# A change to a kernel

A Trainium2 kernel in raw Bass. Each change is traced through the code before it is run; then its result is given, and at the end why.

## The inputs

From the reference program:

~~~python
kernel_name = 'mk_conv_preact_d2_conv_nchw32_f63137'
_drawn_inputs = setup_inputs
def setup_inputs(seed: int = 0):
    np.random.seed(seed)
    _w = jnp.asarray
    def _rec_inputs():
        import jax
        import jax.numpy as jnp
        _gk = jax.random.key(seed)
        x = 7.22e-05 + 1 * jax.random.normal(jax.random.fold_in(_gk, 1), (4, 32, 256, 256), jnp.float32)
        return x
    x = _rec_inputs()
    def _L0_conv_setup():
        import jax, jax.numpy as jnp
        import numpy as np
        PI = np.pi
        EPS_A = 0.0001
        def _frft_1d(x, a):
            a = jnp.clip(a, EPS_A, 2.0 - EPS_A)
            N = x.shape[-1]
            x = jnp.fft.ifftshift(x, axes=-1)
            alpha = a * PI / 2.0
            tan_a2 = jnp.tan(a * PI / 4.0)
            sin_a = jnp.sin(alpha)
            n = jnp.arange(N, dtype=jnp.float32) - N // 2
            c1 = jnp.exp(-1j * PI * n ** 2 * tan_a2 / N)
            c2 = jnp.exp(-1j * PI * n ** 2 / (N * sin_a))
            y = jnp.fft.ifft(jnp.fft.fft(x * c1, axis=-1) * c2, axis=-1)
            y = y * c1 / jnp.sqrt(jnp.abs(sin_a) + 1e-12)
            return jnp.fft.fftshift(y, axes=-1)
        def _frft2d(x, ax, ay):
            y = _frft_1d(x, ay)
            y = jnp.swapaxes(_frft_1d(jnp.swapaxes(y, -1, -2), ax), -1, -2)
            return y
        key = jax.random.key(seed)
        kx, = jax.random.split(key, 1)
        B, C, H, W = (4, 32, 256, 256)
        x = jax.random.normal(kx, (B, C, H, W), dtype=jnp.float32)
        alpha = jnp.float32(0.5)
        w = jnp.zeros((C, 2 * C), dtype=jnp.float32)
        w = w.at[jnp.arange(C), jnp.arange(C)].set(1.0)
        return {'x': x, 'alpha': alpha, 'w': w}
    _L0_conv_all = _L0_conv_setup()
    _L0_conv_in = {k: v for k, v in _L0_conv_all.items() if k in ('alpha', 'w', )}
    del _L0_conv_all
    def _L1_conv_setup():
        import jax, jax.numpy as jnp
        import numpy as np
        key = jax.random.key(seed)
        k1, k2 = jax.random.split(key)
        x = jax.random.normal(k1, (8, 32, 252, 252), dtype=jnp.float32)
        weight = jax.random.normal(k2, (32, 32, 5, 5), dtype=jnp.float32)
        return {'x': x, 'weight': weight}
    _L1_conv_all = _L1_conv_setup()
    _L1_conv_in = {k: v for k, v in _L1_conv_all.items() if k in ('weight', )}
    del _L1_conv_all
    return {
        "x": x,
        "L0_conv_alpha": _L0_conv_in["alpha"],
        "L0_conv_w": _L0_conv_in["w"],
        "L1_conv_weight": _L1_conv_in["weight"],
    }
def setup_inputs(seed=0):
    import zlib
    import numpy as np
    out = dict(_drawn_inputs(seed))
    spreads = {}
    factors = {}
    for name, (base, spread) in spreads.items():
        noise = np.random.default_rng([zlib.crc32(name.encode()), seed]).standard_normal(out[name].shape)
        drawn = base * np.exp(spread * noise) if base else spread * noise
        out[name] = jnp.asarray(drawn.astype(out[name].dtype))
    for name, factor in factors.items():
        out[name] = (out[name] * factor).astype(out[name].dtype)
    return out
~~~

## The kernel

This version passes the check below. Parts that the changes do not touch are left out, as marked.

~~~python
from contextlib import ExitStack
import numpy as np
import concourse.bass as bass
from concourse import mybir
P = 128
F32 = mybir.dt.float32
F16 = mybir.dt.float16
I32 = mybir.dt.int32
ALU = mybir.AluOpType
ACT = mybir.ActivationFunctionType
AX_X = mybir.AxisListType.X
PI = float(np.float32(np.pi))
PI_LOW = float(np.pi - np.float64(np.float32(np.pi)))
HALF_PI = float(np.float32(np.pi / 2))
HALF_PI_LOW = float(np.pi / 2 - np.float64(np.float32(np.pi / 2)))
TWO_PI_A = 6.28125
TWO_PI_B = float(np.float32(2 * np.pi - TWO_PI_A))
TWO_PI_C = float(np.float32(2 * np.pi - TWO_PI_A - np.float64(np.float32(2 * np.pi - TWO_PI_A))))
ROUND = 12582912.0
X_SCALE = 64.0
G_SCALE = 4096.0
W_SCALE = 128.0
EPS = 1e-5
def frft_conv_kernel(nc, x, alpha, grid_sq, dft_cos, dft_sin, mix_w, conv_w, tap, quad_mean, out, x1_dram):
    B, C, H, W = x.shape
    Q = P // C
    NPAIR = C // 2
    NB = H // P
    EW, OW = W // 2 + 1, W // 2 - 1
    NBLK = H // Q + 1
    NUNIT = NBLK // 2 + 1
    HALF = NUNIT // 2
    ROWS = (HALF * 2 * Q, HALF * 2 * Q + Q)
    RMAX = ROWS[1]
    EXT = H + 4
    WP = W + 4
    KT = 5
    NOUT = H // Q // 2
    AHEAD = 3
    LINKS1 = 10
    LINKS2 = 15
    CB = 5
    assert P == Q * C and NB == 2 and NBLK == 65 and NUNIT == 33 and NOUT == 2 * HALF
    with ExitStack() as ctx:
        def sb(name, shape, dt=F32):
            return ctx.enter_context(nc.sbuf_tensor(name, shape, dt))
        psum = ctx.enter_context(nc.psum_tensor("psum", [P, 8, 512], F32))
        arena = sb("arena", [P, 8 * RMAX * C // 2])
        Zflat = arena[:, :].bitcast(F16).rearrange("p (l n) -> p l n", l=8)
        Z = arena[:, :].bitcast(F16).rearrange("p (t k r c) -> p t k r c", t=2, k=4, c=C)
# ... lines 51 to 73 left out
        sq = sb("sq", [P, 2, 2, 2, W])
# ... lines 75 to 91 left out
        names = """primed consts_in first_in0 first_in1 parts_done gcol_hi gcol_lo gcol_ready setup_p setup_v setup_a setup_mm g_ready mid_in link raw_in0 raw_in1 norm_own norm_done raw_n raw_hi raw_lo
            s1_mm s1_free z_hi zmid_in s2_mm y_free odd_done sq_done sum_done r_done d_done rec_done u_done at_done
            sgn_done ang_done mix_mm x1_done st2_done res_in0 res_in1 res_in2 res_in3 x1_out0 x1_out1 x1_out2 x1_out3
            st_in0 st_in1 st1_done st1_v st1_p st1_a gn2_v gn2_p gn2_a w_in w_ready link1 link2
            xc_in xc_more_in xc_pad xc_n xc_extra xc_dif xc_hi xc_lo cv_mm cv_part cv_free cv_out0 cv_out1""".split()
        S = {n: ctx.enter_context(nc.semaphore(n)) for n in names}
# ... lines 98 to 108 left out
        def rows_of(s, n):
            return psum[:, 2 * s:2 * s + 2, :].rearrange("p j (i r) -> p (j i) r", i=2)[:, :, 0:n]
        PRIME = {"raw_n": 2, "raw_lo": 2, "s1_free": 4, "y_free": 2, "cv_free": 2, "cv_part": 2, "cv_out0": 64, "cv_out1": 64,
                 "st1_done": 2, "xc_lo": 1, "w_ready": 1, "x1_out0": 16, "x1_out1": 16, "x1_out2": 16, "x1_out3": 16}
        def wait(eng, name, n):
            eng.wait_ge(S[name], n + PRIME.get(name, 0))
        class Pair:
            def __init__(self, p, j, c, k):
                self.p, self.j, self.c, self.k = p, j, c, k
        def walk(eng, step, n, start, ahead):
            for u, pair in ((0, Pair(0, 0, 0, 0)), (1, None), (2, Pair(1, 1, 0, 0))):
                start(u)
                step(u, u, pair)
            with eng.Fori(0, 3) as i:
                for q in range(4):
                    step(4 * i + (q + 3), (q + 3) % 4,
                         Pair(4 * i + (q + 2), q % 2, 2 * i + (1 + q // 2), (1 + q // 2) % 2))
            for u in range(15, n + 3):
                ahead(u - 15)
                step(u, u % 4, {HALF - 1: Pair(HALF - 2, 0, HALF // 2 - 1, 1), HALF + 1: Pair(HALF - 1, 1, HALF // 2 - 1, 1)}.get(u))
        class Half:
            def __init__(self, b, h, conv, stats):
                self.b, self.h, self.conv, self.stats = b, h, conv, stats
                self.n = HALF + h
                self.first = b * NUNIT + HALF * h
                self.pairs = (b * 2 + h) * NPAIR
                self.chans = (b * 2 + h) * C
                self.rows = ROWS[h]
            def has(self, v):
                return not isinstance(v, int) or 0 <= v < self.n
            def blocks(self, v):
                return 1 if isinstance(v, int) and v == HALF else 2
            def next_chunk(self, pair, j):
                if pair is None or not self.conv or pair.j != j or (self.h and isinstance(pair.c, int) and pair.c == HALF // 2 - 1):
                    return None
                return pair.c + (HALF // 2 * self.h + 1)
            def ended(self, u, pair):
                if not self.conv:
                    return None
                if pair is not None and pair.j == 0 and not (isinstance(u, int) and u == 0):
                    return pair.c + (HALF // 2 * self.h - 1)
                return HALF // 2 * self.h + HALF // 2 - 1 if isinstance(u, int) and u == HALF + 2 else None
            def stat(self, u):
                p = u - 3
                if not self.stats or self.h or (isinstance(p, int) and not 0 <= p < HALF):
                    return None
                return p
        def batches(eng, half, last_conv):
            def batch(b, conv, stats):
                half(Half(b, 0, conv, stats))
                half(Half(b, 1, conv, stats))
            batch(0, False, True)
            with eng.Fori(1, B - 1) as b:
                batch(b, True, True)
            batch(B - 1, True, False)
            last_conv()
        def after(hf):
            if hf.h == 0:
                return Half(hf.b, 1, hf.conv, hf.stats)
            return Half(hf.b + 1, 0, True, True) if hf.stats else None
        GCOL = ((0, 0, EW), (3 * EW, 1, OW))
        def gcol_part(j):
            base, first, n = GCOL[j]
            part = parts[:, j, :].rearrange("p (i n) -> p i n", i=2)[:, :, first:first + n]
            return (part, *(Gcol[:, t, base + n:base + 3 * n].rearrange("p (i n) -> p i n", i=2) for t in range(2)))
        def minus_im(j):
            base, _, n = GCOL[j]
            return [Gcol[:, t, base:base + n] for t in range(2)]
        def four_channels(k):
            return trf[:, 2 * k:2 * k + 2].rearrange("p s b i w -> p (s b) (i w)")
        block = ctx.enter_context(nc.Block())
        @block.sync
        def _(sp):
# ... lines 182 to 189 left out
            def load_stats(b, p):
                wait(sp, "st1_done", b * C + 2 * p)
                for k in range(2):
                    sp.dma_start(stat_in[:, k, :], x_stat[bass.ds(b, 1), :, bass.ds(2 * p + k, 1), :]
                                 .rearrange("b p c n -> (b p) (c n)")).then_inc(st_in[k], 16)
            def load_raw(hf, g, k, free=False):
                if not free:
                    wait(sp, "raw_n", hf.pairs + g - 1)
                sp.dma_start(raw[:, k, :, :, :], x_rows[bass.ds(hf.b, 1), :, bass.ds(2 * g, 2), :, :]
                             .rearrange("b p c k w -> (b p) c k w")).then_inc(raw_in[k], 16)
# ... lines 200 to 206 left out
            for r, (t, im) in enumerate(((0, 0), (0, 0), (1, 0), (0, 1), (0, 1), (1, 1))):
                first = neg_mid[0:1, t, :] if im else Grow[0:1, t, 1, 0, 1:1 + EW]
                second = Grow[0:1, t, 1, 0 if im else 1, 1:1 + EW]
                sp.dma_start(Gmid[r:r + 1, 0:EW], first).then_inc(S["mid_in"], 16)
                sp.dma_start(Gmid[r:r + 1, EW:2 * EW], second).then_inc(S["mid_in"], 16)
            def load_res(hf, u, s):
                b, h = hf.b, hf.h
                per = 9 if s == 0 else 8
                wait(sp, f"x1_out{s}", b * (16 * per) + 64 * h + 4 * (u - s))
                for q in range(Q):
# ... lines 217 to 219 left out
                    elif isinstance(u, int) and u == HALF:
                        r = [H - 1, H - 2, H - 3, 2][q]
                        rows = x[bass.ds(b, 1), :, r:r + 1, :]
                    else:
                        rows = x[bass.ds(b, 1), :, bass.ds(row, 2, step=4), :]
                    sp.dma_start(res[C * q:C * q + C, s, 0:hf.blocks(u), :], rows.rearrange("b c r w -> (b c) r w"))\
                      .then_inc(res_in[s], 16)
            def load_chunk(cb, e, buf=x1t, ring=1):
                wait(sp, "xc_lo", cb * HALF + e + (1 - ring))
                sp.dma_start(buf[:, 0:CB, 1:1 + W], x1_dram[bass.ds(cb, 1), :, bass.ds(4 * e, CB), :]
                             .rearrange("b p j w -> (b p) j w")).then_inc(S["xc_in" if buf is x1t else "xc_more_in"], 16)
            def store_out(cb, c, k):
                wait(sp, "cv_free", cb * NOUT + 2 * c + (k + 1))
                for q in range(Q):
                    sp.dma_start(out[bass.ds(cb, 1), :, bass.ds(16 * c + (4 * k + q), 2, step=8), :]
                                 .rearrange("b c r w -> (b c) r w"), outs[C * q:C * q + C, k, :, :])\
                      .then_inc(cv_out[k], 16)
            def load_weights(cb):
                sp.wait_ge(S["u_done"], (cb + 1) * NUNIT)
                sp.dma_start(convw_raw[:, 0:2], conv_w).then_inc(S["w_in"], 16)
            def start_conv(cb):
                for s in range(4):
                    wait(sp, f"x1_out{s}", (cb + 1) * (16 * (9 if s == 0 else 8)))
                load_chunk(cb, 0)
            def pre(hf):
                load_raw(hf, 1, 1)
                load_raw(hf, 0, 0, free=True)
            def ahead(hf, k):
                if hf and k in (1, 2):
                    load_raw(hf, k + 1, k - 1)
            def half(hf):
# ... lines 251 to 263 left out
                def step(u, s, pair):
                    e = hf.next_chunk(pair, 0)
                    if e is not None:
                        load_chunk(b - 1, e)
                    if hf.stat(u) is not None:
                        load_stats(b + 1, u - 3)
                    if hf.has(u - 1) and not (isinstance(u, int) and u == 1):
                        load_res(hf, u - 1, (s + 3) % 4)
                    if hf.has(u - 3):
                        v, t, m = u - 3, (s + 1) % 4, hf.blocks(u - 3)
                        sp.wait_ge(S["x1_done"], hf.first + v + 1)
                        sp.dma_start(x1_dram[bass.ds(b, 1), :, bass.ds(2 * v + 2 * HALF * hf.h, m), :]
                                     .rearrange("b p j w -> (b p) j w"), res[:, t, 0:m, :]).then_inc(x1_out[t], 16)
                    c = hf.ended(u, pair)
                    if c is not None:
                        for k in range(2):
                            store_out(b - 1, c, k)
# ... lines 281 to 302 left out
        def _(pool):
# ... lines 304 to 309 left out
            for j in range(2):
                part, hi, lo = gcol_part(j)
                ins = nc.gpsimd.tensor_tensor(lo, part, hi, ALU.subtract)
            ins.then_inc(S["gcol_lo"], 1)
            def pair_lo(hf, g, k):
                pool.wait_ge(S["raw_hi"], hf.pairs + g + 1)
                nc.gpsimd.tensor_tensor(split[:, k, 1], fold[:, k % 2], split[:, k, 0], ALU.subtract)\
                    .then_inc(S["raw_lo"], 1)
            def ahead(hf, k):
                if hf and k < 2:
                    pair_lo(hf, k, k)
            def chunk_differences(cb, e, buf=x1t):
                pool.wait_ge(S["xc_n"], cb * HALF + e + 1)
                nc.gpsimd.tensor_tensor(buf[:, 5, :], buf[:, 2, :], buf[:, 3, :], ALU.subtract)\
                    .then_inc(S["xc_extra"], 1)
                nc.gpsimd.tensor_tensor(buf[:, 0, :], buf[:, 0, :], buf[:, 1, :], ALU.subtract)
                pool.wait_ge(S["xc_extra"], cb * HALF + e + 1)
                nc.gpsimd.tensor_tensor(buf[:, 2:5:2, :], buf[:, 2:5:2, :], buf[:, 1:4:2, :], ALU.subtract)\
                    .then_inc(S["xc_dif"], 1)
            def chunk_lo(cb, e, k, buf=x1t):
                pool.wait_ge(S["xc_hi"], cb * HALF + e + 1)
                nc.gpsimd.tensor_tensor(conv_in[:, k, 1], buf[:, :, :], conv_in[:, k, 0], ALU.subtract)\
                    .then_inc(S["xc_lo"], 1)
            def half(hf):
# ... lines 334 to 341 left out
                def step(u, s, pair):
                    if hf.has(u):
                        n = hf.blocks(u)
                        pool.wait_ge(S["sq_done"], hf.first + u + 1)
                        nc.gpsimd.tensor_tensor(sq[:, s % 2, 0, 0:n], sq[:, s % 2, 0, 0:n], sq[:, s % 2, 1, 0:n], ALU.add)\
                            .then_inc(S["sum_done"], 1)
                    if hf.has(u - 1):
                        v, t, m = u - 1, (s + 3) % 4, hf.blocks(u - 1)
                        pool.wait_ge(S["rec_done"], hf.first + v + 1)
                        nc.gpsimd.tensor_tensor(ang[:, t, 0:m], trf[:, t, 0:m, 0, :], sq[:, t % 2, 0, 0:m], ALU.mult)\
                            .then_inc(S["u_done"], 1)
                    if hf.has(u):
                        pool.wait_ge(S["r_done"], hf.first + u + 1)
                        nc.gpsimd.tensor_tensor(sq[:, s % 2, 0, 0:n], sq[:, s % 2, 1, 0:n], mag[:, s, 0:n], ALU.add)\
                            .then_inc(S["d_done"], 1)
                    e = hf.next_chunk(pair, 0)
                    if e is not None:
                        chunk_differences(hf.b - 1, e)
                    e = hf.next_chunk(pair, 1)
                    if e is not None:
                        chunk_lo(hf.b - 1, e, 1 - pair.k)
                walk(pool, step, hf.n, lambda k: None, lambda k: ahead(after(hf), k))
            def last():
                chunk_differences(B - 1, 0)
                chunk_lo(B - 1, 0, 0)
                chunk_differences(B - 1, 1, x1t_more)
                with pool.Fori(0, HALF // 2 - 1) as i:
                    chunk_lo(B - 1, 2 * i + 1, 1, x1t_more)
                    chunk_differences(B - 1, 2 * i + 2, x1t)
                    chunk_lo(B - 1, 2 * i + 2, 0, x1t)
                    chunk_differences(B - 1, 2 * i + 3, x1t_more)
                chunk_lo(B - 1, HALF - 1, 1, x1t_more)
# ... lines 374 to 377 left out
        def _(act):
            A = nc.scalar
            act.wait_ge(S["setup_v"], 1)
            A.activation(grid[:, 0, :], grid[:, 1, :], ACT.Sin).then_inc(S["setup_a"], 1)
            act.wait_ge(S["setup_v"], 2)
            A.activation(grid[:, 1, :], grid[:, 1, :], ACT.Sin).then_inc(S["setup_a"], 1)
            act.wait_ge(S["parts_done"], 1)
            for j in range(2):
                part, hi, lo = gcol_part(j)
                ins = A.copy(hi, part)
            ins.then_inc(S["gcol_hi"], 1)
            act.wait_ge(S["gcol_lo"], 1)
            for j in range(2):
                _, hi, lo = gcol_part(j)
# ... lines 392 to 394 left out
            def root_of_variance1(b):
                act.wait_ge(S["st1_v"], b * 3 + 3)
                A.activation(gn1[:, 3, :], gn1[:, 1, :], ACT.Sqrt).then_inc(S["st1_a"], 1)
            def root_of_variance2(cb):
                act.wait_ge(S["gn2_v"], cb * 4 + 3)
                A.activation(gn2[:, 5:6], gn2[:, 4:5], ACT.Sqrt).then_inc(S["gn2_a"], 1)
            def pair_hi(hf, g, k):
                wait(act, "raw_n", hf.pairs + g + 1)
                A.copy(split[:, k, 0], fold[:, k % 2]).then_inc(S["raw_hi"], 1)
            def normalise(hf, g, k):
                act.wait_ge(S["link1"], (hf.b + 1) * LINKS1)
                act.wait_ge(raw_in[k], (hf.pairs + g) * 8 + (16 - 8 * k))
                A.activation(raw[:, k, 1], raw[:, k, 1], ACT.Identity, bias=gn1[:, 5, bass.ds(g, 1)],
                             scale=gn1[:, 4, bass.ds(g, 1)]).then_inc(S["norm_done"], 1)
            def chunk_hi(cb, e, k, buf=x1t):
                act.wait_ge(S["xc_dif"], cb * HALF + e + 1)
                A.copy(conv_in[:, k, 0], buf[:, :, :]).then_inc(S["xc_hi"], 1)
            def rows_out(cb, c, k):
                act.wait_ge(S["cv_mm"], cb * (3 * HALF) + 3 * c + (2 * k + 1))
                wait(act, f"cv_out{k}", cb * (HALF * 64) + c * 64)
                A.activation(outs[:, k, :, :], psum[:, 5 + 2 * k, :].rearrange("p (j w) -> p j w", j=2),
                             ACT.Identity, bias=gn2[:, 8:9], scale=gn2[:, 9:10]).then_inc(S["cv_part"], 1)
            def ahead(hf, k):
                if hf and k == 0:
                    normalise(hf, 0, 0)
                    normalise(hf, 1, 1)
                    pair_hi(hf, 0, 0)
                if hf and k == 1:
                    pair_hi(hf, 1, 1)
                if hf and k == 2:
                    normalise(hf, 2, 0)
            def half(hf):
                def product_hi(c, s):
                    act.wait_ge(S["s1_mm"], hf.chans + c + 1)
                    A.activation(Z[:, 0, :, 0:hf.rows, bass.ds(c, 1)].rearrange("p k r c -> p k (r c)"),
                                 rows_of(s, hf.rows), ACT.Copy, scale=1.0 / G_SCALE).then_inc(S["z_hi"], 1)
                def pair(g, k):
                    for e in range(2):
                        product_hi(2 * g + e, (2 * k + e) % 4)
                    pair_hi(hf, g + AHEAD, (k + AHEAD) % 4)
                    if not isinstance(g, int) or g + AHEAD + 1 < NPAIR:
                        normalise(hf, g + (AHEAD + 1), (k + AHEAD + 1) % 2)
                pair_hi(hf, 2, 2)
                normalise(hf, 3, 1)
                turns = 1 if hf.h == 0 and hf.conv else 0
                for k in range(4 * turns):
                    pair(k, k)
                if turns:
                    root_of_variance2(hf.b - 1)
                with act.Fori(turns, NPAIR // 4 - 1) as i:
                    for k in range(4):
                        pair(4 * i + k, k)
                pair(NPAIR - 4, 0)
                if hf.h == 0 and hf.conv:
                    chunk_hi(hf.b - 1, 0, 0)
                for c in range(C - 2 * AHEAD, C):
                    product_hi(c, c % 4)
                def angle(u, s):
                    if hf.has(u - 2):
                        v, t, m = u - 2, (s + 2) % 4, hf.blocks(u - 2)
                        act.wait_ge(S["u_done"], hf.first + v + 1)
                        A.activation(ang[:, t, 0:m], ang[:, t, 0:m], ACT.Arctan).then_inc(S["at_done"], 1)
                        A.activation(trf[:, t, 0:m, 1, :], trf[:, t, 0:m, 1, :], ACT.Sign).then_inc(S["sgn_done"], 1)
                def roots(u, s):
                    if hf.has(u):
                        n = hf.blocks(u)
                        wait(act, "y_free", hf.first + u + 1)
                        A.activation(sq[:, s % 2, 0, 0:n], trf[:, s, 0:n, 0, :], ACT.Square)
                        A.activation(sq[:, s % 2, 1, 0:n], trf[:, s, 0:n, 1, :], ACT.Square).then_inc(S["sq_done"], 1)
                        act.wait_ge(S["sum_done"], hf.first + u + 1)
                        A.activation(mag[:, s, 0:n], sq[:, s % 2, 0, 0:n], ACT.Sqrt, bias=tiny[:, 0:1])
                        A.activation(sq[:, s % 2, 1, 0:n], trf[:, s, 0:n, 1, :], ACT.Abs).then_inc(S["r_done"], 1)
                def step(u, s, pair):
                    c = hf.ended(u, pair)
                    if c is not None:
                        rows_out(hf.b - 1, c, 1)
                    if hf.has(u):
                        n = hf.blocks(u)
                        act.wait_ge(S["s2_mm"], hf.first + u + 1)
                        k = 2 * (s % 2)
                        A.copy(odd[:, s % 2, 0:n, :], psum[:, k:k + n, 2 * EW:512])
                        A.copy(trf[:, s, 0:n, :, 0:EW:EW - 1], psum[:, k:k + n, 0:2 * EW]
                               .rearrange("p j (i w) -> p j i w", i=2)[:, :, :, 0:EW:EW - 1]).then_inc(S["odd_done"], 1)
                    angle(u, s)
                    e = hf.next_chunk(pair, 1)
                    if e is not None:
                        chunk_hi(hf.b - 1, e, 1 - pair.k)
                    roots(u, s)
                    if pair is not None and hf.conv and pair.j:
                        rows_out(hf.b - 1, pair.c + HALF // 2 * hf.h, 0)
                def start(k):
                    if k == 2 and hf.h == 1 and hf.stats:
                        root_of_variance1(hf.b + 1)
                walk(act, step, hf.n, start, lambda k: ahead(after(hf), k))
            def last():
                root_of_variance2(B - 1)
                chunk_hi(B - 1, 0, 0)
                with act.Fori(0, HALF // 2 - 1) as i:
                    for k in range(2):
                        chunk_hi(B - 1, 2 * i + (k + 1), 1 - k, (x1t_more, x1t)[k])
                        for e in range(2):
                            rows_out(B - 1, 2 * i + k, e)
                chunk_hi(B - 1, HALF - 1, 1, x1t_more)
                for k in range(4):
                    rows_out(B - 1, HALF - 2 + k // 2, k % 2)
            root_of_variance1(0)
            for k in range(4):
                ahead(Half(0, 0, False, True), k)
            batches(act, half, last)
        @block.vector
        def _(dve):
            V = nc.vector
            chain = [0]
            def link(ins):
                chain[0] += 1
                ins.then_inc(S["link"], 1)
                dve.wait_ge(S["link"], chain[0])
            def first_stats(groups):
                for g in groups:
                    dve.wait_ge(first_in[g % 2], 16 * (g // 2) + 16)
                    for c in range(4):
                        V.bn_stats(bst1[:, 4 * g + c, :], four_channels(g % 2)[:, c, :]).then_inc(S["st1_done"], 1)
            V.memset(ones[:, :], 1.0 / P)
            V.memset(tiny[:, :], 2.0 ** -60)
            dve.wait_ge(S["consts_in"], 16 * 7)
            a = sc[:, 1:2]
            link(V.tensor_scalar(a, sc[:, 0:1], float(np.float32(1e-4)), float(np.float32(2.0 - 1e-4)), ALU.max, ALU.min))
            y, z, acc = ang_s[:, 0, :], ang_s[:, 1, :], ang_s[:, 2, :]
            link(V.tensor_scalar(sc[:, 2:3], a, PI, None, ALU.mult))
            link(V.tensor_scalar(y[:, 0:1], sc[:, 2:3], 0.5, None, ALU.mult))
            link(V.tensor_scalar(y[:, 1:2], sc[:, 2:3], 0.25, None, ALU.mult))
            link(V.tensor_scalar(y[:, 2:3], y[:, 1:2], -1.0, HALF_PI, ALU.mult, ALU.add))
            link(V.tensor_scalar(y[:, 2:3], y[:, 2:3], HALF_PI_LOW, None, ALU.add))
            link(V.tensor_scalar(sc[:, 3:4], y[:, 0:1], -1.0, PI, ALU.mult, ALU.add))
            link(V.tensor_scalar(sc[:, 3:4], sc[:, 3:4], PI_LOW, None, ALU.add))
            link(V.tensor_tensor(y[:, 0:1], y[:, 0:1], sc[:, 3:4], ALU.min))
            link(V.tensor_tensor(z, y, y, ALU.mult))
            fact = [-1 / 6, 1 / 120, -1 / 5040, 1 / 362880, -1 / 39916800, 1 / 6227020800, -1 / 1307674368000]
            link(V.tensor_scalar(acc, z, fact[6], fact[5], ALU.mult, ALU.add))
# ... lines 534 to 553 left out
            link(V.tensor_scalar(kk, kk, ROUND, None, ALU.subtract))
            for part in (TWO_PI_A, TWO_PI_B, TWO_PI_C):
                link(V.scalar_tensor_tensor(th, kk, -part, th, ALU.mult, ALU.add))
            V.tensor_scalar(kk, th, 3.1415925, -3.1415925, ALU.min, ALU.max).then_inc(S["setup_v"], 1)
            dve.wait_ge(S["setup_a"], 1)
# ... lines 559 to 614 left out
            def pair_stats(b, p):
                for k in range(2):
                    dve.wait_ge(st_in[k], (b - 1) * (16 * NPAIR) + 16 * p + 16)
                    V.bn_stats(bst1[:, bass.ds(2 * p + k, 1), :].rearrange("p c s -> p (c s)"), stat_in[:, k, :])\
                        .then_inc(S["st1_done"], 1)
            def link1(ins, b, n):
                ins.then_inc(S["link1"], 1)
                dve.wait_ge(S["link1"], b * LINKS1 + n)
            mean, var, w0, w1 = (gn1[:, n, :] for n in range(4))
            def spread1(b):
                dve.wait_ge(S["st1_done"], (b + 1) * C + PRIME["st1_done"])
                V.memset(gn1[:, 2:4, :], 0.0)
                for g in range(NPAIR):
                    ins = V.bn_aggr(mv1[:, g, :], bst1[:, 2 * g:2 * g + 2, :].rearrange("p c s -> p (c s)"))
                ins.then_inc(S["st1_v"], 1)
            def mean1(b):
                dve.wait_ge(S["st1_p"], b * 2 + 1)
                link1(V.tensor_copy(gn1[:, 0:2, :], sums1.rearrange("p (g s) -> p s g", s=2)), b, 1)
                link1(V.tensor_tensor(w0, mv1[:, :, 0], mean, ALU.subtract), b, 2)
                V.tensor_tensor(w0, w0, w0, ALU.mult).then_inc(S["st1_v"], 1)
# ... lines 635 to 652 left out
            def link2(ins, b, n):
                ins.then_inc(S["link2"], 1)
                dve.wait_ge(S["link2"], b * LINKS2 + n)
            def fold_pair(hf, g, k):
# ... lines 657 to 661 left out
                for c in range(2):
                    dve.wait_ge(S["norm_done" if c else "norm_own"], hf.pairs + g + 1)
                    a = raw[:, k, c]
                    V.tensor_tensor(fold[:, k, 0, c, :, 1:P], a[:, :, 1:P], a[:, :, W - 1:P:-1], ALU.add)
# ... lines 666 to 669 left out
            def ahead(hf, k):
                if hf and k in (0, 1, 3):
                    fold_pair(hf, k - k // 3, (0, 1, None, 0)[k])
            def normalise_x1(cb, e, buf=x1t, loads=None):
                dve.wait_ge(S["xc_in" if buf is x1t else "xc_more_in"], (cb * HALF + e + 1 if loads is None else loads) * 16)
                V.tensor_scalar(buf[:, 0:CB, 1:1 + W], buf[:, 0:CB, 1:1 + W], gn2[:, 11:12], gn2[:, 12:13],
                                ALU.mult, ALU.add).then_inc(S["xc_pad"], 1)
                dve.wait_ge(S["xc_pad"], cb * HALF + e + 1)
                V.tensor_copy(buf[:, 0:CB, 0:1], buf[:, 0:CB, 2:3])
                V.tensor_copy(buf[:, 0:CB, W + 1:W + 2], buf[:, 0:CB, W - 1:W])
                V.tensor_copy(buf[:, 0:CB, W + 2:W + 3], buf[:, 0:CB, W - 2:W - 1])
                V.tensor_copy(buf[:, 0:CB, W + 3:W + 4], buf[:, 0:CB, 3:4]).then_inc(S["xc_n"], 1)
            def add_middle(cb, c):
                dve.wait_ge(S["cv_mm"], cb * (3 * HALF) + 3 * c + 2)
                for k in range(2):
                    wait(dve, "cv_part", cb * NOUT + 2 * c + (k + 1))
                    V.scalar_tensor_tensor(outs[:, k], psum[:, 6, :].rearrange("p (j w) -> p j w", j=2), gn2[:, 9:10],
                                           outs[:, k], ALU.mult, ALU.add).then_inc(S["cv_free"], 1)
            def spread2(b):
                dve.wait_ge(S["st2_done"], (b + 1) * NBLK)
                link2(V.tensor_copy(bst2[0:C, 0, :], bst2[0:C, NBLK - 1, :]), b, 1)
                V.memset(gn2[:, 4:8], 0.0)
                V.bn_aggr(gn2[:, 0:2], bst2[:, 0:NBLK - 1, :].rearrange("p j s -> p (j s)")).then_inc(S["gn2_v"], 1)
            def mean2(b):
                dve.wait_ge(S["gn2_p"], b * 3 + 1)
                link2(V.tensor_copy(gn2[:, 2:4], sums2[:, 0:2]), b, 2)
                link2(V.tensor_tensor(gn2[:, 6:7], gn2[:, 0:1], gn2[:, 2:3], ALU.subtract), b, 3)
                V.tensor_tensor(gn2[:, 7:8], gn2[:, 6:7], gn2[:, 6:7], ALU.mult).then_inc(S["gn2_v"], 1)
            def var2(b):
                dve.wait_ge(S["gn2_p"], b * 3 + 2)
                dve.wait_ge(S["gn2_v"], b * 4 + 2)
                V.scalar_tensor_tensor(gn2[:, 4:5], sums2[:, 2:3], EPS, gn2[:, 3:4], ALU.add, ALU.add)\
                    .then_inc(S["gn2_v"], 1)
# ... lines 703 to 716 left out
            def factor2(b):
                dve.wait_ge(S["gn2_p"], b * 3 + 3)
                link2(V.tensor_scalar(gn2[:, 13:14].bitcast(I32), sums2[:, 3:4].bitcast(I32), 0x7F800000, None,
                                      ALU.bitwise_and), b, 12)
                V.tensor_copy(gn2[:, 8:9], gn2[:, 2:3])
                V.tensor_scalar(gn2[:, 9:10], gn2[:, 13:14], 1.0 / (W_SCALE * X_SCALE), None, ALU.mult)
                link2(V.reciprocal(gn2[:, 14:15], gn2[:, 13:14]), b, 13)
                link2(V.tensor_tensor(convw_raw[:, 2], convw_raw[:, 0], convw_raw[:, 1], ALU.add), b, 14)
                V.tensor_scalar(gn2[:, 14:15], gn2[:, 14:15], W_SCALE, None, ALU.mult).then_inc(S["link2"], 1)
            def weights(b):
                dve.wait_ge(S["link2"], (b + 1) * LINKS2)
                V.tensor_scalar(convw[:, 0], convw_raw[:, :, :, :], gn2[:, 14:15], None, ALU.mult)\
                    .then_inc(S["w_ready"], 1)
                wait(dve, "w_ready", b * 2 + 1)
                V.scalar_tensor_tensor(convw[:, 1], convw_raw[:, :, :, :], gn2[:, 14:15], convw[:, 0],
                                       ALU.mult, ALU.subtract).then_inc(S["w_ready"], 1)
            def half(hf):
                b = hf.b
                def product_lo(c, s):
                    dve.wait_ge(S["z_hi"], hf.chans + c + 1)
                    V.scalar_tensor_tensor(Z[:, 1, :, 0:hf.rows, bass.ds(c, 1)].rearrange("p k r c -> p k (r c)"),
                                           rows_of(s, hf.rows), 1.0 / G_SCALE,
                                           Z[:, 0, :, 0:hf.rows, bass.ds(c, 1)].rearrange("p k r c -> p k (r c)"),
                                           ALU.mult, ALU.subtract).then_inc(S["s1_free"], 1)
                def pair(g, k):
                    fold_pair(hf, g + AHEAD, (k + AHEAD) % 2)
                    for e in range(2):
                        product_lo(2 * g + e, (2 * k + e) % 4)
                parts = {1: mean2, 3: var2, 4: scale2, 5: factor2} if hf.h == 0 and hf.conv else {}
                if parts:
                    spread2(b - 1)
                peeled = 7 if parts else 1
                for g in range(peeled):
                    pair(g, g)
                    if g in parts:
                        parts[g](b - 1)
                with dve.Fori(0, (NPAIR - AHEAD - peeled) // 2) as i:
                    for k in range(2):
                        pair(2 * i + (k + peeled), k + peeled)
                if parts:
                    normalise_x1(b - 1, 0)
                    weights(b - 1)
                for c in range(C - 2 * AHEAD, C):
                    product_lo(c, c % 4)
                def step(u, s, pair):
                    c = hf.ended(u, pair)
                    if c is not None:
                        add_middle(b - 1, c)
                    if hf.has(u):
                        n, k = hf.blocks(u), 2 * (s % 2)
                        dve.wait_ge(S["odd_done"], hf.first + u + 1)
                        ev = psum[:, k:k + n, 0:2 * EW].rearrange("p j (i w) -> p j i w", i=2)[:, :, :, 1:EW - 1]
                        od = odd[:, s % 2, 0:n, :].rearrange("p j (i w) -> p j i w", i=2)
                        V.tensor_tensor(trf[:, s, 0:n, :, 1:EW - 1], ev, od, ALU.add)
                        V.tensor_tensor(trf[:, s, 0:n, :, W - 1:EW - 1:-1], ev, od, ALU.subtract).then_inc(S["y_free"], 1)
                    if hf.has(u - 1):
                        v, t, m = u - 1, (s + 3) % 4, hf.blocks(u - 1)
                        d = sq[:, t % 2, 0, 0:m]
                        dve.wait_ge(S["d_done"], hf.first + v + 1)
                        V.reciprocal(d, d).then_inc(S["rec_done"], 1)
                    if hf.has(u - 2):
                        v, t, m = u - 2, (s + 2) % 4, hf.blocks(u - 2)
                        dve.wait_ge(S["sgn_done"], hf.first + v + 1)
                        V.scalar_tensor_tensor(ang[:, t, 0:m], ang[:, t, 0:m], float(np.pi / 4), trf[:, t, 0:m, 1, :],
                                               ALU.subtract, ALU.mult).then_inc(S["ang_done"], 1)
                    if hf.has(u - 3):
                        v, t, m = u - 3, (s + 1) % 4, hf.blocks(u - 3)
                        per = 9 if t == 0 else 8
                        dve.wait_ge(S["mix_mm"], hf.first + v + 1)
                        if isinstance(v, int):
                            dve.wait_ge(res_in[t], b * (64 * per) + 256 * hf.h + 64 * (v // 4 + 1))
                        else:
                            dve.wait_ge(res_in[t], b * (64 * per) + 256 * hf.h + 16 * v + (64 - 16 * t))
                        V.tensor_tensor(res[:, t, 0:m, :], psum[:, 4, 0:256 * m].rearrange("p (j w) -> p j w", j=m),
                                        res[:, t, 0:m, :], ALU.add).then_inc(S["x1_done"], 1)
                        dve.wait_ge(S["x1_done"], hf.first + v + 1)
                        for e in range(m):
                            V.bn_stats(bst2[:, bass.ds(2 * v + (e + 2 * HALF * hf.h), 1), :].rearrange("p c s -> p (c s)"),
                                       res[:, t, e, :]).then_inc(S["st2_done"], 1)
                    if hf.stat(u) is not None:
                        pair_stats(b + 1, u - 3)
                    e = hf.next_chunk(pair, 0)
                    if e is not None:
                        normalise_x1(b - 1, e)
                def start(k):
                    if hf.h == 1 and hf.stats:
                        (spread1, mean1, scale1)[k](b + 1)
                walk(dve, step, hf.n, start, lambda k: ahead(after(hf), k))
            def last():
                for part in (spread2, mean2, var2, scale2, factor2):
                    part(B - 1)
                normalise_x1(B - 1, 0)
                weights(B - 1)
                normalise_x1(B - 1, 1, x1t_more, 1)
                with dve.Fori(0, HALF // 2 - 1) as i:
                    for e, buf, loads in ((0, x1t, (B - 1) * HALF + i + 2), (1, x1t_more, i + 2)):
                        normalise_x1(B - 1, 2 * i + (e + 2), buf, loads)
                        add_middle(B - 1, 2 * i + e)
                for c in (HALF - 2, HALF - 1):
                    add_middle(B - 1, c)
            for k in range(4):
                ahead(Half(0, 0, False, True), k)
            batches(dve, half, last)
        @block.tensor
        def _(pe):
            T = nc.tensor
            pe.wait_ge(S["g_ready"], 1)
            for j, r, tables in ((0, 0, (0,)), (1, 0, (1,)), (2, 1, (0, 1))):
                terms = [(t, k) for t in tables for k in range(2)]
                for t, k in terms:
                    ins = T.matmul(psum[:, j, :], dft[:, t, k, P * r:P * r + P], kern[:, t, k, :],
                                   start=(t, k) == terms[0], stop=(t, k) == terms[-1])
            ins.then_inc(S["setup_mm"], 1)
            def sum1(b, n):
                pe.wait_ge(S["st1_v"], b * 3 + (n + 1))
                if n == 0:
                    T.matmul(sums1, ones[:, :], mv1[:, :, :].rearrange("p g s -> p (g s)"), start=True, stop=True)\
                        .then_inc(S["st1_p"], 1)
                else:
                    T.matmul(sums1_sq, ones[:, :], gn1[:, 2, :], start=True, stop=True).then_inc(S["st1_p"], 1)
            def sum2(cb, n):
                pe.wait_ge(S["gn2_v"], cb * 4 + (1, 2, 4)[n])
                to, by, of = ((sums2[:, 0:2], quadm, gn2[:, 0:2]), (sums2[:, 2:3], quadm, gn2[:, 7:8]),
                              (sums2[:, 3:4], ones, wmax[:, 1:2]))[n]
                T.matmul(to, by[:, :], of, start=True, stop=True).then_inc(S["gn2_p"], 1)
            def sum2_read(cb, n):
                name, value = (("link2", cb * LINKS2 + 2), ("gn2_v", cb * 4 + 3), ("link2", cb * LINKS2 + 12))[n]
                pe.wait_ge(S[name], value)
            def conv_part(cb, chunk, k, j):
# ... lines 846 to 848 left out
                cut = len(passes) // 2
                for n, mine in ((0, passes), (1, passes[:cut])) if j == 0 else ((1, passes[cut:]), (2, passes)):
                    if n == 0:
                        wait(pe, "cv_part", cb * NOUT + 2 * chunk - 1)
                    if n == 1 and j == 0:
                        wait(pe, "cv_free", cb * NOUT + 2 * chunk)
                    if n == 2:
                        wait(pe, "cv_part", cb * NOUT + 2 * chunk)
                    blocks = (slice(0, 6, 5), slice(1, 4, 2), slice(2, 5, 2))[n]
                    for kx, xt, wt in mine:
                        ins = T.matmul(psum[:, 5 + n, :], convw[:, wt, (0, 2, 1)[n], kx, :],
                                       conv_in[:, k, xt, blocks, 4 - kx:4 - kx + W],
                                       start=(kx, xt, wt) == passes[0], stop=(kx, xt, wt) == passes[-1])
                    if n != 1 or j == 1:
                        ins.then_inc(S["cv_mm"], 1)
            def half(hf):
                b, R = hf.b, hf.rows
                first_row = ROWS[0] * hf.h
                def channel(c, k, e, sums=None):
                    s = (2 * k + e) % 4
                    wait(pe, "s1_free", hf.chans + c - 3)
                    first = not isinstance(hf.first, int) or hf.first > 0
                    if first and s == 0:
                        wait(pe, "y_free", hf.first)
                    if first and s == 2:
                        pe.wait_ge(S["x1_done"], hf.first)
                    if s >= 2 and hf.conv:
                        wait(pe, "cv_free", (b - 1) * NOUT + HALF * hf.h)
                    if sums is not None:
                        sum2(b - 1, sums)
                    for f in range(2):
                        n = 0
                        if f == 1 and sums is not None:
                            sum2_read(b - 1, sums)
                        for kb in range(NB):
                            for xt, gt in ((0, 0), (0, 1), (1, 0)):
                                ins = T.matmul(psum[:, 2 * s + f, :].rearrange("p (i r) -> p i r", i=2)[:, :, 0:R],
                                               split[:, k, xt, f, e, kb, :],
                                               Grow[:, gt, kb, :, first_row:first_row + R], start=n == 0, stop=n == 5)
                                n += 1
                    ins.then_inc(S["s1_mm"], 1)
                pe.wait_ge(S["g_ready"], 2)
                def rows_pair(g, k, sums=None):
                    wait(pe, "raw_lo", hf.pairs + g + 1)
                    for e in range(2):
                        channel(2 * g + e, k, e, None if e else sums)
                turns = 2 if hf.h == 0 and hf.conv else 0
                for g in range(4 * turns):
                    rows_pair(g, g % 4, {3: 0, 5: 1, 7: 2}.get(g))
                with pe.Fori(turns, NPAIR // 4) as i:
                    for k in range(4):
                        rows_pair(4 * i + k, k)
                def transform(u, s, n):
                    if isinstance(u, int) and u == 0:
                        pe.wait_ge(S["gcol_ready"], 1)
                        pe.wait_ge(S["mid_in"], 192)
                        pe.wait_ge(S["zmid_in"], (b * 2 + hf.h + 1) * 96)
                    wait(pe, "y_free", hf.first + u - 1)
                    for j in range(n):
                        cols = bass.ds((2 * u + j) * P, P)
                        for f, base, w, at in ((0, 0, EW, 0), (1, 3 * EW, OW, 2 * EW)):
                            dst = psum[:, 2 * (s % 2) + j, at:at + 2 * w]
                            m = 0
                            for ri in range(2):
                                for zt, gt in ((0, 0), (0, 1), (1, 0)):
                                    c0 = base + (1 - ri) * w
                                    ins = T.matmul(dst, Zflat[:, 4 * zt + 2 * f + ri, cols], Gcol[:, gt, c0:c0 + 2 * w],
                                                   start=m == 0, stop=f == 1 and m == 5)
                                    m += 1
                            if f == 0:
                                ins = T.matmul(dst, Zmid[:, cols], Gmid[:, :], start=False, stop=True)
                    ins.then_inc(S["s2_mm"], 1)
                def mix(u, s, n):
                    pe.wait_ge(S["ang_done"], hf.first + u + 1)
                    if not isinstance(hf.first + u, int) or hf.first + u > 0:
                        pe.wait_ge(S["x1_done"], hf.first + u)
                    dst = psum[:, 4, 0:256 * n]
                    T.matmul(dst, mixw[:, 0, :], mag[:, s, 0:n].rearrange("p j w -> p (j w)"), start=True, stop=False)
                    T.matmul(dst, mixw[:, 1, :], ang[:, s, 0:n].rearrange("p j w -> p (j w)"),
                             start=False, stop=True).then_inc(S["mix_mm"], 1)
                def step(u, s, pair):
                    if isinstance(u, int) and u == 0:
                        wait(pe, "s1_free", hf.chans + C)
                    def part():
                        if pair is not None and hf.conv:
                            conv_part(b - 1, pair.c + HALF // 2 * hf.h, pair.k, pair.j)
                    early = isinstance(u, int) and u in (0, HALF + 1)
                    if early:
                        part()
                    if hf.has(u):
                        transform(u, s, hf.blocks(u))
                    if hf.has(u - 3):
                        mix(u - 3, (s + 1) % 4, hf.blocks(u - 3))
                    if not early:
                        part()
                def start(k):
                    if k and hf.h == 1 and hf.stats:
                        sum1(b + 1, k - 1)
                walk(pe, step, hf.n, start, lambda k: None)
            def last():
                wait(pe, "cv_free", (B - 1) * NOUT)
                for n in range(3):
                    sum2(B - 1, n)
                with pe.Fori(0, HALF // 2) as i:
                    for k in range(2):
                        for j in range(2):
                            conv_part(B - 1, 2 * i + k, k, j)
            for n in range(2):
                sum1(0, n)
            batches(pe, half, last)
def kernel(**inputs):
    import concourse.bacc as bacc
    from concourse.bass_utils import run_bass_kernel_spmd
    f32 = mybir.dt.float32
    x = np.ascontiguousarray(inputs["x"])
    B, C, H, W = x.shape
    Q = P // C
    w0 = np.asarray(inputs["L0_conv_w"])
    w1 = np.asarray(inputs["L1_conv_weight"])
    KT = w1.shape[-1]
    mix_w = np.zeros((P, 2, P), w0.dtype)
    for q in range(Q):
        for part in range(2):
            mix_w[q * C:(q + 1) * C, part, q * C:(q + 1) * C] = w0[:, part * C:(part + 1) * C].T
    conv_w = np.zeros((P, 2, KT, P), w1.dtype)
    tap = np.zeros((P, 2, P), np.float32)
    for q in range(Q):
        for ky in range(KT):
            kb, qi = divmod(q + 4 - ky, Q)
            for kx in range(KT):
                conv_w[qi * C:(qi + 1) * C, kb, kx, q * C:(q + 1) * C] = w1[:, :, ky, kx].T
        kb, qi = divmod(q + 1, Q)
        tap[qi * C:(qi + 1) * C, kb, q * C:(q + 1) * C] = np.eye(C, dtype=np.float32)
    group = (np.arange(P) % C) // 2
    quad_mean = ((group[:, None] == group[None, :]) / (2.0 * Q)).astype(np.float32)
    n = np.arange(W)
    pos = np.minimum(n, W - n).astype(np.float64) ** 2
    frq = (n - W // 2).astype(np.float64) ** 2
    grid_sq = np.concatenate([pos.reshape(2, P).T, frq.reshape(2, P).T, np.tile(pos, (P, 1))], axis=1).astype(np.float32)
    turn = 2 * np.pi * (np.outer(n, n) % W) / W
    arrays = {
        "x": x, "alpha": np.asarray(inputs["L0_conv_alpha"]).reshape(1, 1), "grid_sq": grid_sq,
        "dft_cos": np.cos(turn).astype(np.float32), "dft_sin": np.sin(turn).astype(np.float32),
        "mix_w": mix_w, "conv_w": conv_w, "tap": tap, "quad_mean": quad_mean,
    }
    nc = bacc.Bacc("TRN2", target_bir_lowering=False, num_devices=1)
    args = [nc.dram_tensor(k, a.shape, f32, kind="ExternalInput").ap() for k, a in arrays.items()]
    args.append(nc.dram_tensor("out", x.shape, f32, kind="ExternalOutput").ap())
    args.append(nc.dram_tensor("x1_dram", (B, P, H // Q + 1, W), f32, kind="Internal").ap())
    frft_conv_kernel(nc, *args)
# ... lines 999 to 1001 left out
~~~

## The check

Each version is built for the chip and then run in the instruction-level simulator with its race detector on. The run must end, and the outputs must be finite and agree with the reference within bounds. A version can fail by a data race, a semaphore race, a deadlock, NaN or inf, wrong values, a read of memory that it has not written, or a refusal by the build. The simulator fills memory that was never written with NaN and refuses most reads of bytes that still belong to an earlier tile. The race detector takes semaphore waits and drains, with what follows from them, as order. Queue order serves between TensorE's matmuls and transposes, except in the row-tile case below; on another engine it does not order a compute instruction's write after an earlier compute instruction's read, whatever the distance. It also counts as data races, when nothing orders them, two engines on one PSUM bank and 32-partition quadrant, reads included; two matmuls from different row tiles of one tiling mode into one bank and quadrant; and two Pool instructions in which different Q7 cores both read or both write the same 16 partitions, the cores being counted from each operand's start partition. A wait on an engine's compute instruction covers its earlier compute instructions. Most reads of SBUF or PSUM bytes last written under another tensor's name are refused, padding included.

## Change 1, to the kernel above

~~~diff
--- before.py
+++ after.py
@@ -449,9 +449,9 @@
                     chunk_hi(hf.b - 1, 0, 0)
                 for c in range(C - 2 * AHEAD, C):
                     product_hi(c, c % 4)
-                def angle(u, s):
-                    if hf.has(u - 2):
-                        v, t, m = u - 2, (s + 2) % 4, hf.blocks(u - 2)
+                def angle(v, t):
+                    if hf.has(v):
+                        m = hf.blocks(v)
                         act.wait_ge(S["u_done"], hf.first + v + 1)
                         A.activation(ang[:, t, 0:m], ang[:, t, 0:m], ACT.Arctan).then_inc(S["at_done"], 1)
                         A.activation(trf[:, t, 0:m, 1, :], trf[:, t, 0:m, 1, :], ACT.Sign).then_inc(S["sgn_done"], 1)
@@ -459,6 +459,8 @@
                     if hf.has(u):
                         n = hf.blocks(u)
                         wait(act, "y_free", hf.first + u + 1)
+                        if hf.has(u - 2) and s % 2 == 0:
+                            act.wait_ge(S["u_done"], hf.first + u - 1)
                         A.activation(sq[:, s % 2, 0, 0:n], trf[:, s, 0:n, 0, :], ACT.Square)
                         A.activation(sq[:, s % 2, 1, 0:n], trf[:, s, 0:n, 1, :], ACT.Square).then_inc(S["sq_done"], 1)
                         act.wait_ge(S["sum_done"], hf.first + u + 1)
@@ -475,7 +477,9 @@
                         A.copy(odd[:, s % 2, 0:n, :], psum[:, k:k + n, 2 * EW:512])
                         A.copy(trf[:, s, 0:n, :, 0:EW:EW - 1], psum[:, k:k + n, 0:2 * EW]
                                .rearrange("p j (i w) -> p j i w", i=2)[:, :, :, 0:EW:EW - 1]).then_inc(S["odd_done"], 1)
-                    angle(u, s)
+                    if s % 2:
+                        angle(u - 3, (s + 1) % 4)
+                        angle(u - 2, (s + 2) % 4)
                     e = hf.next_chunk(pair, 1)
                     if e is not None:
                         chunk_hi(hf.b - 1, e, 1 - pair.k)
@@ -774,8 +778,10 @@
                         d = sq[:, t % 2, 0, 0:m]
                         dve.wait_ge(S["d_done"], hf.first + v + 1)
                         V.reciprocal(d, d).then_inc(S["rec_done"], 1)
-                    if hf.has(u - 2):
-                        v, t, m = u - 2, (s + 2) % 4, hf.blocks(u - 2)
+                    for v, t in ((u - 3, (s + 1) % 4), (u - 2, (s + 2) % 4)) if s % 2 else ():
+                        if not hf.has(v):
+                            continue
+                        m = hf.blocks(v)
                         dve.wait_ge(S["sgn_done"], hf.first + v + 1)
                         V.scalar_tensor_tensor(ang[:, t, 0:m], ang[:, t, 0:m], float(np.pi / 4), trf[:, t, 0:m, 1, :],
                                                ALU.subtract, ALU.mult).then_inc(S["ang_done"], 1)
@@ -937,10 +943,10 @@
                         part()
                     if hf.has(u):
                         transform(u, s, hf.blocks(u))
+                    if not early:
+                        part()
                     if hf.has(u - 3):
                         mix(u - 3, (s + 1) % 4, hf.blocks(u - 3))
-                    if not early:
-                        part()
                 def start(k):
                     if k and hf.h == 1 and hf.stats:
                         sum1(b + 1, k - 1)
~~~

### Trace

1. The hunks, in order.
 - Scalar `angle` now takes `(v, t)`. It touches `ang`, `trf[..,1,:]`, `u_done`, `at_done`, `sgn_done`.
 - `roots` gains `act.wait_ge(S["u_done"], hf.first + u - 1)` for even `s`, before the writes to `sq[:, s % 2]`.
 - Scalar `step` calls `angle` for `u-3` and `u-2` on odd `s` only.
 - Vector `step` runs the `ang` product for `u-3` and `u-2` on odd `s` only (`sgn_done`, `ang_done`).
 - Tensor `step` runs `part()` (banks 5 to 7) before `mix` (bank 4).

2. Coverage of blocks. `s` equals `u % 4`, so odd `s` is odd `u`, including inside `Fori`, where `s` is a Python int.
 - h=0, n=16: u=1 gives v=-2,-1, both rejected by `has`. u=3 gives 0,1. u=11 gives 8,9. u=17 gives 14,15, which is the end.
 - h=1, n=17: u=19 gives v=16 with slot (3+1)%4=0=16%4 and `blocks(16)`=1; v=17 is rejected.
 - Each block is handled once and in rising order on both engines, so the counts `hf.first + v + 1` stay exact. In the loop the first symbolic trip has u=3, so `has` returning True for a symbol never admits a negative block.

3. Is `ang` ready when `mix(u-3)` asks for it? At odd u=3, mix(0) needs `ang_done` 1, given in Vector step 3. At u=4, mix(1) needs 2, also given in step 3. At u=18, mix(15) was served at u=17. At u=19, mix(16) is served in Vector step 19, ahead of the `mix_mm` wait in that same step. The counts suffice.

4. `sq` has two slots. Can `Square` of block u overwrite slot u%2 while Pool still multiplies by block u-2? Formerly `angle(u-2)` waited for `u_done` in the same step. On odd u it still does, before `roots`. On even u the new wait is `hf.first + u - 1`, exactly block (u-2)+1; u=4 waits for block 2. That Pool multiply follows `rec_done`, which follows `d_done`, so the earlier readers of `sq[..,1,..]` are covered too. At u=0 and u=1 the preceding half's last `angle` has waited for all of its `u_done`.

5. `trf` has four slots. The Scalar copy of block u writes edge columns of slot u%4, while the Vector product of block u-4 read that slot, now possibly as late as step u-1. Scalar first waits `s2_mm` for u. Tensor issues transform(u) after step u-1, whose mix(u-4) waited `ang_done` for u-4. That product waited `sgn_done`, itself after `u_done`, so Pool's and Scalar's accesses are also behind it.
 - Vector's own write of `trf` at step u comes after its step u-1 wait on `x1_done`, whose increment is issued after that product. The write-after-read is closed by a semaphore, not by queue order.

6. `ang` and `mag`. Pool writes `ang[:, t]` for v after `rec_done` of v, issued in Vector step v+1. Vector step v already waited `mix_mm` for v-3, which covers mix(v-4), the old reader. Scalar writes `mag[:, s]` for u after `y_free` of u, and Vector step u-1 had waited `mix_mm` for u-4. Both reuses are ordered.
 - `Sign` overwrites imaginary parts that `Square` and `Abs` read; `r_done`, then `d_done`, `rec_done` and `u_done` stand between them.

7. `chunk_hi` sits after the place where even steps used to wait. Does it lose an order? It writes `conv_in[:, k, 0]` for chunk c+1, last read by matmuls of chunk c-1. On Scalar, `rows_out(c-1, 1)` in the j=0 step before waited `cv_mm` 3(c-1)+3, which covers both parts of c-1. For the u=17 case, c=7, e=8, the wait came at u=15 for chunk 6. `u_done` was never the line that held it.

8. Tensor reorder: can `part()` wait on something that needs the mix behind it? Take u=5, Pair j=0, c=2.
 - Chunk data: Pool `chunk_lo` for chunk 2 ends Pool step 4. It needs Scalar step 4, Vector's reciprocal in step 4 and the load from SP step 3; none needs mix(2). The opening lines of `conv_part` are left out, so its data wait is not visible; this producer schedule is printed.
 - `cv_part` for c-1: `rows_out(1,0)` at the end of Scalar step 4, needing `u_done` of block 2 from Pool step 3.
 - `cv_free` 2c: `add_middle(1)` at the start of Vector step 5, after step 4, which needs mix(1) in Tensor step 4. It also needs `rows_out(1,1)` at the start of Scalar step 5, whose `cv_out` wait reaches the store in SP step 3, after x1 of block 0.
 - So nothing leads back to mix(2). At u=4, j=1 waits `cv_part` for chunk 0, given at the start of Scalar step 3. At u=15 the shape matches u=5; u=0 and u=17 keep the old order through `early`.

9. The other new pairing: Scalar step u odd waits `u_done` of u-2, from Pool step u-1, which needs Vector's reciprocal in step u-1, ahead of that step's x1. Vector step u-2's x1 needs mix(u-5) from Tensor step u-2. For u=5 that is mix(0), ready since Vector step 3. No cycle. The new even wait at u=16, h=1 asks block 14, Pool step 15, which needs Scalar step 15 only. The `ahead` calls at u=15 to 18 come before each step; Pool's `pair_lo` there needs `pair_hi` from Scalar's same position, reached after step 15.

10. PSUM order. Could `part` at u=3 lean on mix(0)'s wait to protect the sums from `sum1`? The declaration of `sums1` is left out. In the printed order conv already writes bank 5 at u=0 and banks 6 and 7 at u=2, before Vector's third `start` part is tied to Tensor. Transform fills 512 columns of banks 0 to 3. Mix into bank 4 still waits `ang_done` in Vector step 3, after that `start`. Conv banks 5 and 7 are held by `cv_part`, bank 6 by `cv_free`. The Trainium skill's PSUM page counts collisions by bank and quadrant, and mix stays in bank 4, apart from conv.

11. Legality: no operand shape, dtype or buffer changed. Arithmetic is the same, and accumulation flags stay within their own banks, so values do not move.

12. Weighing: no fault found. The riskiest access is the even-step `Square` into `sq`, closed by the added `u_done` wait; next is the blocking `part()` ahead of `mix`, whose waits reach only earlier mixes. The forecast is a pass, with the small remainder on the left-out lines.

Verdict before the run: it passes the check (chance of passing: 90 in 100).

### Result

The version passed the check. It also gave the right result on a Trainium2 chip.

## Why change 1 passed

A near version failed with a data race:

~~~text
RaceCondition: Single-core race (core 0)
WRITE(sq) without proper synchronization with prior op READ(sq) which is Pool instruction #29, but this WRITE is only synchronized with Pool instructions through #28.
Prior Instruction I-3807 :  PL TensorTensor wait:S[rec_done]>=1 out=[dt.float32@ang_set:[[2048, 128], [1, 512]]] in=[dt.float32@trf_set:[[4096, 128], [512, 2], [1, 256]], dt.float32@sq_set:[[2048, 128], [1, 512]]] op=AluOpType.mult  update:S[u_done]++1
Current Instruction I-4982 : ACT Activation wait:S[y_free]>=5 out=[dt.float32@sq_set:[[2048, 128], [1, 512]]] in=[dt.float32@trf_set+2048:[[4096, 128], [512, 2], [1, 256]], 0, 1, 0] func=ActivationFunctionType.Square 
~~~

From that version to this one:

~~~diff
--- before.py
+++ after.py
@@ -460,4 +460,6 @@
                         n = hf.blocks(u)
                         wait(act, "y_free", hf.first + u + 1)
+                        if hf.has(u - 2) and s % 2 == 0:
+                            act.wait_ge(S["u_done"], hf.first + u - 1)
                         A.activation(sq[:, s % 2, 0, 0:n], trf[:, s, 0:n, 0, :], ACT.Square)
                         A.activation(sq[:, s % 2, 1, 0:n], trf[:, s, 0:n, 1, :], ACT.Square).then_inc(S["sq_done"], 1)
~~~

`sq` has two slots, indexed `s % 2`, so `Square` of block u overwrites what Pool's multiply for block u-2 reads as `sq[:, t % 2, 0, 0:m]`. Before the change, `angle(u, s)` ran in every Scalar step before `roots` and waited `u_done` for block u-2, which ordered that reuse. Moving `angle` to odd `s` removes that wait from even steps. The other wait there, `y_free`, does not replace it: Vector's sums for block u come after its reciprocal for block u-2 was issued, but nothing shows that Pool's later multiply has finished.

The near version lacks only `act.wait_ge(S["u_done"], hf.first + u - 1)`. Its message names that pair. `y_free>=5`, less the prime of 2, is `hf.first + u + 1` = 3, so u=2 in the first half. The prior read waits `rec_done>=1` and so multiplies block 0. The write is ordered only through Pool instruction #28; the read is #29. With the added line, u=2 waits `u_done` 1, the increment of that very multiply. Odd steps still wait through `angle(u - 2, (s + 2) % 4)` before `roots`.

The deciding rule is in the message and the stated check: the write needs an order through semaphores after the other engine's read. The near version on a chip: not run.

The trace in hindsight. The forecast was right. Step 4 decided it: it named the slot reuse and the added `u_done` wait, and its counts recompute (u=4 waits for block 2).

Step 9 is false at "which needs Scalar step 15 only": Pool's multiply of block 14 also waits `rec_done`, from Vector's reciprocal in step 15. Its closing words "reached after step 15" are false for the call at u=15: Scalar's `ahead` with k=0 issues that `pair_hi` before its step 15; only the k=1 call, at u=16, comes after it. There is still no cycle.

Step 10 is false at "banks 6 and 7 at u=2": with j=0 `conv_part` also runs `(1, passes[:cut])`, so bank 6 is first written at u=0. The ordering conclusion does not depend on it.

Step 8 rested partly on the left-out opening of `conv_part`, and step 10 on the unseen declaration of `sums1`. The passing run settles both doubts for the check; the correct chip result supports them for that run.

To carry over. When a change moves a stage to every second step, list each buffer reuse that the moved stage's wait also ordered, and check that every skipped step still waits for the slot's last reader on the other engine.
